# A change to a kernel

A Trainium2 kernel in raw Bass. Each change is traced through the code before it is run; then its result is given, and at the end why.

## The inputs

From the reference program:

~~~python
kernel_name = 'mk_adj_preln_d2_adj_128_7fbbe4'
~~~

The reference program's inputs, by name, type and shape:

~~~text
x: float32 [16, 1024, 128]
adj: float32 [16, 1024, 1024]
nodemask: int32 [16, 1024]
L0_gnn_W0: float32 [128, 128]
L0_gnn_b0: float32 [128]
L0_gnn_W1: float32 [128, 128]
L0_gnn_b1: float32 [128]
L0_gnn_W2: float32 [128, 128]
L0_gnn_b2: float32 [128]
L1_gnn_Wr1: float32 [128, 128]
L1_gnn_Wx1: float32 [128, 128]
L1_gnn_b1: float32 [128]
L1_gnn_g1: float32 [128]
L1_gnn_be1: float32 [128]
L1_gnn_Wr2: float32 [128, 128]
L1_gnn_Wx2: float32 [128, 128]
L1_gnn_b2: float32 [128]
L1_gnn_g2: float32 [128]
L1_gnn_be2: float32 [128]
L1_gnn_Wr3: float32 [128, 128]
L1_gnn_Wx3: float32 [128, 128]
L1_gnn_b3: float32 [128]
L1_gnn_g3: float32 [128]
L1_gnn_be3: float32 [128]
L1_gnn_Wl: float32 [384, 128]
L1_gnn_bl: float32 [128]
~~~

## The kernel

This version passes the check below. Parts that the changes do not touch are left out, as marked.

~~~python
from contextlib import ExitStack
import numpy as np
import concourse.bass as bass
from concourse import mybir
F32 = mybir.dt.float32
F32R = mybir.dt.float32r
F16 = mybir.dt.float16
BF16 = mybir.dt.bfloat16
FP8 = mybir.dt.float8e4
U8 = mybir.dt.uint8
I32 = mybir.dt.int32
ALU = mybir.AluOpType
# ... lines 13 to 15 left out
N = 1024
D = 128
NK = 8
# ... lines 19 to 22 left out
Q = 4
# ... lines 24 to 28 left out
def bc(ap, n):
    return ap.unsqueeze(2).to_broadcast([ap.shape[0], ap.shape[1], n])
def blk(k):
    return slice(k * 128, k * 128 + 128)
# ... lines 33 to 36 left out
def over_rows(row):
    return row.unsqueeze(1).to_broadcast([128, NK, 128])
class Scope:
    def __init__(self, nc, ctx, name, bank=None):
        self.nc, self.ctx, self.name, self.bank, self.taken = nc, ctx, name, bank, 0
    def sb(self, name, shape, dt=F32):
        return self.ctx.enter_context(self.nc.sbuf_tensor(f"{self.name}_{name}", shape, dt))
    def ps(self, name, shape, dt=F32):
        return self.ctx.enter_context(self.nc.psum_tensor(f"{self.name}_{name}", shape, dt))
    def sems(self, names):
        names = names.split()
        if self.bank is None:
            return {n: self.ctx.enter_context(self.nc.semaphore(f"{self.name}_{n}")) for n in names}
        first, self.taken = self.taken, self.taken + len(names)
        assert self.taken <= len(self.bank)
        return dict(zip(names, self.bank[first:]))
# ... lines 53 to 56 left out
        if act:
            block.scalar(act)
        if dve:
            block.vector(dve)
        if pool:
            block.gpsimd(pool)
        if sp:
            block.sync(sp)
def clear(e, bank):
    nums = [s.num for s in bank]
    e.sem_clear(range(nums[0], nums[-1] + 1))
def build(nc, A):
    with ExitStack() as top:
        def sb(name, shape, dt=F32):
            return top.enter_context(nc.sbuf_tensor(name, shape, dt))
        C = {}
        C["ident"] = sb("ident", [128, 128])
        C["ident8"] = sb("ident8", [128, 128], FP8)
# ... lines 75 to 82 stand in the diff
        C["flags"] = sb("flags", [128, 128])
        C["flag"] = sb("flag", [128, 1], I32)
        S = {}
        for n in ("x1", "z1", "z2", "ag1", "ag2"):
            S[n] = nc.dram_tensor(f"scr_{n}", [G, 128, N], F32, kind="Internal").ap()
        S["keep"] = nc.dram_tensor("scr_keep", [G, NK, 128, N], U8, kind="Internal").ap()
        C["bank"] = [[top.enter_context(nc.semaphore(f"bank{b}_{i}")) for i in range(BANK)] for b in range(2)]
        C["adj"] = [sb(f"adj{i}", [128, NK, N]) for i in range(2)]
        setup(nc, A, C)
        layer0(nc, A, C, S)
        unsettled = changed(nc, C)
        with nc.If(unsettled > 0):
            dilate_all(nc, A, C, S)
        C["adj"].append(sb("adj2", [128, NK, N]))
        C["onesf"] = sb("onesf", [128, 128])
        C["W"] = sb("W", [128, 12, 128])
        C["rows"] = sb("rows", [128, 10, 128])
        C["cols"] = sb("cols", [128, 6])
# ... lines 101 to 112 left out
def setup(nc, A, C):
    with ExitStack() as ctx:
        P = Scope(nc, ctx, "s", C["bank"][1])
        S = P.sems("mask ident low upper mine fills")
        mi = P.sb("mi", [128, 128], I32)
        t = P.sb("t", [128, 2, 128])
        def sp(e):
            e.dma_start(mi[:], A["mask"]).then_inc(S["mask"], 16)
            e.wait_ge(S["mask"], 16)
        def pool(e):
            e.memset(C["ident"][:], 0.0).then_inc(S["fills"], 1)
            e.memset(t[:, 0, :], 0.0).then_inc(S["fills"], 1)
            e.wait_ge(S["fills"], 1)
            e.affine_select(out=C["ident"][:], in_=C["ident"][:], compare_op=ALU.not_equal, fill=1.0, base=0,
                            pattern=[[-1, 128]], channel_multiplier=1).then_inc(S["ident"], 1)
            e.wait_ge(S["fills"], 2)
            e.affine_select(out=t[:, 0, :], in_=t[:, 0, :], compare_op=ALU.is_ge, fill=1.0, base=0,
                            pattern=[[-1, 128]], channel_multiplier=1).then_inc(S["low"], 1)
            e.wait_ge(S["ident"], 1)
            e.wait_ge(S["low"], 1)
            e.tensor_tensor(t[:, 1, :], t[:, 0, :], C["ident"][:], ALU.add).then_inc(S["upper"], 1)
# ... lines 134 to 149 stand in the diff
            e.tensor_copy(C["tri"][:], t[:, 0, :], saturate=False)
            e.wait_ge(S["upper"], 1)
            e.tensor_scalar(C["U2"][:, 0:128], t[:, 1, :], 2.0, None, ALU.mult)
            e.tensor_scalar(C["UL"][:, 0:128], t[:, 1, :], 2.0, None, ALU.mult)
        run(nc, dve=dve, pool=pool, sp=sp)
def weights(nc, A, C):
    with ExitStack() as ctx:
        P = Scope(nc, ctx, "w")
        S = P.sems("loads")
        def sp(e):
            e.dma_start(C["W"][:], A["W"]).then_inc(S["loads"], 16)
            e.dma_start(C["rows"][:], A["rows"].partition_broadcast(128)).then_inc(S["loads"], 16)
            e.dma_start(C["cols"][:], A["cols"]).then_inc(S["loads"], 16)
            e.wait_ge(S["loads"], 48)
        def dve(e):
            e.memset(C["onesf"][:], 1.0)
            e.tensor_tensor(C["mf2"][:], C["mf"][:], C["mf"][:], ALU.mult)
        run(nc, dve=dve, sp=sp)
def col8(t, g):
    return t[:, g * NK:g * NK + NK]
class DilationPlan:
# ... lines 171 to 200 left out
    def rowload(self):
        self.out.append(("row", self.rows))
        self.signs.append(("sign", self.rows))
# ... lines 204 to 207 left out
    def stage(self, load, odd, step):
        kind, *a = step
        if self.fills and odd:
# ... lines 211 to 238 left out
def layer0_plan():
# ... lines 240 to 248 left out
    lead, total, done, late = 12, 6 * G * NK, 0, []
    at, width = 0.0, sum(s[0] for s in dil.stages)
    agenda = {}
    def put(halves, steps):
        for h, s in zip(halves, steps):
# ... lines 254 to 258 left out
    for idx in range(2 * NK * 3 * G):
# ... lines 260 to 285 left out
        while done < len(dil.stages) and at * (total - lead) < (idx + 1 - lead) * width:
            flush()
            w, *stage = dil.stages[done]
            late += dil.stage(*stage)
            at += w
            done += 1
    flush()
    out += [("posta", 3 * G - 1), ("postb", 3 * G - 1)]
    for w, *stage in dil.stages[done:]:
        out.extend(dil.stage(*stage))
    return out
def round_of(n, r):
    return PER_QUAD * (n // NK) + sum(ROUNDS[:n % NK]) + r
def lows(n, i):
    return (Q * (NK - 1)) * (n // NK) + Q * (n % NK - 1) + i + 1
def ticks(n, r):
    return 9 * round_of(n, r) + n + (1 if r else 0)
def layer0(nc, A, C, S):
    with ExitStack() as ctx:
# ... lines 305 to 311 stand in the diff
        hT = [P.sb(f"hT{i}", [128, N]) for i in range(2)]
        Hr = [P.sb(f"Hr{i}", [128, NK, 128]) for i in range(2)]
        nh = [P.sb(f"nh{i}", [128, N], F32R) for i in range(2)]
        nl = [P.sb(f"nl{i}", [128, N], F32R) for i in range(2)]
        tmp = P.sb("tmp", [128, NK, 128])
        ew = [P.sb(f"ew{i}", [128, 512]) for i in range(3)]
        acc = [P.ps(f"acc{i}", [128, 512]) for i in range(2)]
        cos = [P.ps(f"cos{i}", [128, 512]) for i in range(2)]
        pp = P.ps("pp", [128, NK, 128])
        lnst, lnmv = P.sb("lnst", [128, NK, 6]), P.sb("lnmv", [128, NK, 2])
        lnsd, lnrs = P.sb("lnsd", [128, NK]), P.sb("lnrs", [128, NK])
        ss, s2, s3, rn = (P.sb(n, [128, NK]) for n in ("rnss", "rns2", "rns3", "rnrn"))
        AT = [P.sb(f"AT{i}", [128, NK, N], FP8) for i in range(Q)]
        R = [P.sb(f"R{i}", [128, NK, N], FP8) for i in range(Q)]
        ats = [P.sb(f"ats{i}", [128, 4, 128]) for i in range(2)]
        af = [P.sb(f"af{i}", [128, 512]) for i in range(3)]
        Ab = [P.sb(f"Ab{i}", [128, N], FP8) for i in range(2 * Q)]
        Au = P.sb("Au", [128, 128], FP8)
# ... lines 330 to 338 stand in the diff
        sm = {n: P.sb(f"sm_{n}", [128, Q]) for n in ("t", "sf", "sc", "va", "h", "b", "c", "b2")}
        Dp = P.ps("D", [128, 2, 512])
        mv4 = C["mv"][:].rearrange("p (g k) -> p g k", k=NK)
        plan = layer0_plan()
        def rank(i):
            return Dp[:, i // 2, (i % 2) * 144:(i % 2) * 144 + 144]
        def fill_of(f):
            quad, r = divmod(f, 2 * Q * NK)
            k, r = divmod(r, 2 * Q)
            return quad, k, r // 2, r % 2
        def row_of(r):
            n, c = divmod(r, 2 * Q)
            return n, c // 2, c % 2
        def sp(e):
            clear(e, C["bank"][1])
            e.dma_start(W[:], A["W"][:, 0:3, :]).then_inc(E["w"], 16)
            e.dma_start(rows[:], A["rows"][0:3, :].partition_broadcast(128)).then_inc(E["w"], 16)
            for kind, *a in plan:
                if kind == "adjload":
# ... lines 358 to 360 left out
                    e.dma_start(adj[g % 2][:, k, :], A["adjT"][g, blk(k), :]).then_inc(E[f"adj{g % 2}{k}"], 16)
# ... lines 362 to 379 left out
                elif kind == "fill":
                    f, = a
                    quad, k, i, h = fill_of(f)
                    if f > 1:
                        e.wait_ge(T["at"], f - 1)
                    e.dma_start(ats[h][:], A["adjT"][quad * Q + i][half(h), blk(k)].rearrange(
                        "(q p) n -> p q n", p=128)).then_inc(T[f"ats{h}"], 16)
                elif kind == "row":
                    r, = a
                    n, i, j = row_of(r)
                    if r > 2:
                        e.wait_ge(T["sign"], r - 2)
                    e.dma_start(af[r % 3][:], A["adj"][n // NK * Q + i, blk(n % NK), half(j)]).then_inc(
                        T[f"af{r % 3}"], 16)
                elif kind == "mask":
                    m, = a
                    e.wait_ge(T["kp"], 2 * m + 2)
                    e.dma_start(S["keep"][m // NK, m % NK], kp[m % 2][:].bitcast(U8)).then_inc(T[f"kps{m % 2}"], 16)
            e.wait_ge(E["xs"], 16 * G)
            e.wait_ge(T["kps0"], 16 * G * NK // 2)
            e.wait_ge(T["kps1"], 16 * G * NK // 2)
        def pool(e):
            for kind, *a in plan:
                if kind == "fill":
                    f, = a
                    quad, k, i, h = fill_of(f)
                    e.wait_ge(T[f"ats{h}"], 16 * (f // 2 + 1))
                    if quad:
                        e.wait_ge(T["wd"], 8 * (8 * (quad - 1) + k) + 2 * i + 2)
                    e.tensor_scalar(AT[i][:, 4 * h:4 * h + 4, blk(k)].bitcast(U8), ats[h][:], 0.0, ONE8,
                                    ALU.is_gt, ALU.mult).then_inc(T["at"], 1)
        def pe(e):
            def transposes(src, done):
                for k in range(NK):
                    t = e.transpose(pp[:, k, :], src(k), C["ident"][:])
                t.then_inc(done, 1)
            def count(i, src):
                e.matmul(rank(i)[:, 0:129], src, C["U2"][:, 0:129], start=True, stop=True).then_inc(T["ct"], 1)
            for kind, *a in plan:
# ... lines 419 to 426 left out
                elif kind == "ha":
# ... lines 428 to 436 left out
                    for k in range(NK):
                        t = e.matmul(pp[:, k, :], hT[g % 2][:, blk(k)], W[:, i, :], start=True, stop=True)
# ... lines 439 to 443 left out
                elif kind == "posta":
# ... lines 445 to 447 left out
                    transposes(lambda k: hT[UNITS[u][0] % 2][:, blk(k)], E["tpost"])
                elif kind == "cos":
# ... lines 450 to 456 left out
                    e.matmul(cos[j][:], n[:, blk(k)], n[:, half(j)], start=True, stop=False)
                    e.matmul(cos[j][:], n[:, blk(k)], m[:, half(j)], start=False, stop=False)
                    e.matmul(cos[j][:], m[:, blk(k)], n[:, half(j)], start=False, stop=True).then_inc(E["cos"], 1)
                elif kind == "agg":
                    idx, = a
                    u, k, j = idx // 16, idx % 16 // 2, idx % 2
                    e.wait_ge(E["ew"], idx + 1)
                    if k == 0 and u:
                        e.wait_ge(E["ev"], 2 * (u - 1) + j + 1)
                    e.matmul(acc[j][:], Hr[u % 2][:, k, :], ew[idx % 3][:], start=(k == 0),
                             stop=(k == NK - 1)).then_inc(E["agg"], 1)
                elif kind == "first":
                    n, i = a
                    quad, k = divmod(n, NK)
                    if k:
                        e.wait_ge(T["low"], lows(n, i))
                    else:
                        e.wait_ge(T["at"], 64 * quad + 8 * k + 2 * i + 2)
                        if quad and i == 0:
# ... lines 476 to 482 stand in the diff
                    n, r = a
                    rr = round_of(n, r)
                    for i in range(Q):
                        if i % 2 == 0:
                            e.wait_ge(T["vr"], Q * rr + i + 2)
                        e.wait_ge(T["sd"], Q * rr + i + 1)
                        count(i, Sd[i][(r + 1) % 2][:])
                elif kind == "wide":
                    n, i, j = a
                    k, K = n % NK, ROUNDS[n % NK]
# ... lines 493 to 508 stand in the diff
                    m, = a
                    quad, i, q = m // 32, m % 32 // NK, m % NK
# ... lines 511 to 517 stand in the diff
                            t = e.matmul(Dp[:, j, blk(b)], R[i][:, 4 * j + b, blk(q)], C["ident8"][:],
                                         start=True, stop=True)
                        t.then_inc(T["tr"], 1)
        def act(e):
            for kind, *a in plan:
                if kind == "lna":
                    g, = a
                    e.wait_ge(E["bag"], NK * (g + 1))
                    e.activation(lnsd[:], lnmv[:, :, 1], ACT.Sqrt, bias=C["eps"][:, 0:1]).then_inc(E["lnsd"], 1)
                elif kind == "lnc":
                    g, = a
                    e.wait_ge(E["tln"], g + 1)
                    if g > 1:
                        e.wait_ge(E["tpost"], g - 1)
                    e.activation(hT[g % 2][:], flat2(pp), ACT.Relu).then_inc(E["relu"], 1)
                elif kind == "hb":
                    u, = a
                    H = Hr[u % 2]
                    e.wait_ge(E["hr"], u + 1)
# ... lines 537 to 553 left out
                                 ACT.Relu if UNITS[u][1] < 2 else ACT.Copy).then_inc(E["ev"], 1)
                elif kind == "sign":
                    r, = a
                    n, i, j = row_of(r)
                    e.wait_ge(T[f"af{r % 3}"], 16 * (r // 3 + 1))
                    if n > 1:
                        e.wait_ge(T["rw"], 8 * (n - 2) + 2 * i + 2)
                    e.activation(Ab[Q * (n % 2) + i][:, half(j)], af[r % 3][:], ACT.Sign,
                                 saturate=False).then_inc(T["sign"], 1)
                elif kind == "rule":
                    n, r = a
                    e.wait_ge(T["ru"], ticks(n, r) + (10 if r == 0 else 9))
                    for i in range(Q):
                        e.activation(vr[:, i, :], rank(i)[:, 0:128], ACT.Abs, bias=sm["b2"][:, i:i + 1],
                                     scale=sm["sc"][:, i:i + 1]).then_inc(T["vr"], 1)
                elif kind == "wide":
                    n, i, j = a
                    c = 8 * n + 2 * i + j
# ... lines 572 to 587 stand in the diff
            base0 = base[:].rearrange("p b i c -> p (b i) c")[:, :, 0]
            for kind, *a in plan:
                if kind == "lna":
                    g, = a
                    x = xt if g == 1 else tmp
                    if g == 1:
                        e.wait_ge(E["xld"], 16)
                    else:
                        e.wait_ge(E["xl"], 16 * max(g, 1))
                    for k in range(NK):
                        e.bn_stats(lnst[:, k, :], x[:, k, :]).then_inc(E["bst"], 1)
                    for k in range(NK):
                        e.wait_ge(E["bst"], NK * g + k + 1)
                        e.bn_aggr(lnmv[:, k, :], lnst[:, k, :]).then_inc(E["bag"], 1)
                elif kind == "lnb":
                    g, = a
                    x = xt if g == 1 else tmp
                    e.wait_ge(E["lnsd"], g + 1)
# ... lines 606 to 609 left out
                    for k in range(NK):
                        t = e.tensor_scalar(tmp[:, k, :], x[:, k, :], lnmv[:, k, 0:1], lnrs[:, k:k + 1],
                                            ALU.subtract, ALU.mult)
# ... lines 613 to 625 left out
                elif kind == "hd":
# ... lines 627 to 630 left out
                    e.tensor_tensor(tmp[:], Hr[u % 2][:], bc(rn[:], 128), ALU.mult).then_inc(E["vn"], 1)
                elif kind == "ho":
                    u, = a
                    e.wait_ge(E["nh"], u + 1)
                    e.tensor_tensor(nl[u % 2][:], flat2(pp), nh[u % 2][:].bitcast(F32), ALU.subtract).then_inc(E["nl"], 1)
# ... lines 636 to 648 left out
                elif kind == "start":
                    n, i = a
                    quad, k = divmod(n, NK)
                    ab = Ab[Q * (n % 2) + i]
                    e.wait_ge(T["at"], 64 * quad + 8 * k + 2 * i + 2)
                    if n and i == 0:
                        e.wait_ge(T["rw"], 8 * n)
                    if k:
                        e.tensor_tensor(AT[i][:, 0:k, blk(k)], AT[i][:, 0:k, blk(k)], R[i][:, 0:k, blk(k)],
                                        ALU.is_gt, saturate=False).then_inc(T["low"], 1)
                    e.wait_ge(T["sign"], 8 * n + 2 * i + 2)
                    if i:
                        e.wait_ge(T["x"], Q * n + i)
                    e.scalar_tensor_tensor(Au[:], ab[:, blk(k)], 0.0, C["tri"][:], ALU.max, ALU.mult,
                                           saturate=False).then_inc(T["au"], 1)
                    e.wait_ge(T["au"], Q * n + i + 1)
                    e.scalar_tensor_tensor(X[i][:], AT[i][:, k, blk(k)], 2.0, Au[:], ALU.mult, ALU.subtract,
                                           saturate=False).then_inc(T["x"], 1)
                elif kind == "rule":
                    n, r = a
                    t0, g0, k = ticks(n, r), n // NK * Q, n % NK
                    mv = mv4[:, g0:g0 + Q, k]
                    e.wait_ge(T["ct"], Q * (round_of(n, r) + 1))
# ... lines 672 to 678 stand in the diff
                    e.wait_ge(T["ru"], t0 + 1)
                    e.tensor_scalar(sm["t"][:], flat4, 0.5, 0.5, ALU.add, ALU.mult).then_inc(T["ru"], 1)
                    e.scalar_tensor_tensor(sm["sc"][:], flat4, 10.5, mv, ALU.is_gt, ALU.mult).then_inc(T["ru"], 1)
                    e.scalar_tensor_tensor(sm["va"][:], flat4, 1.5, mv, ALU.is_gt, ALU.mult).then_inc(T["ru"], 1)
                    e.wait_ge(T["ru"], t0 + 2)
                    e.tensor_scalar(sm["sf"][:], sm["t"][:], MAGIC, MAGIC, ALU.add, ALU.subtract).then_inc(T["ru"], 1)
                    e.wait_ge(T["ru"], t0 + 3)
                    e.tensor_tensor(sm["c"][:], sm["sc"][:], base0, ALU.mult).then_inc(T["ru"], 1)
                    e.wait_ge(T["ru"], t0 + 4)
                    e.scalar_tensor_tensor(sm["h"][:], sm["sc"][:], -4.0, sm["va"][:], ALU.mult, ALU.add).then_inc(T["ru"], 1)
                    e.wait_ge(T["ru"], t0 + 7)
                    e.tensor_tensor(sm["b"][:], sm["sf"][:], sm["h"][:], ALU.mult).then_inc(T["ru"], 1)
                    e.wait_ge(T["ru"], t0 + 8)
                    e.tensor_tensor(sm["b2"][:], sm["b"][:], sm["c"][:], ALU.add).then_inc(T["ru"], 1)
                elif kind == "drop":
                    n, r = a
                    rr = round_of(n, r)
                    if r == 0:
                        e.wait_ge(T["x"], Q * n + Q)
                        if n:
                            e.wait_ge(T["v8"], Q * n)
                    for i in range(Q):
                        e.wait_ge(T["vr"], Q * rr + i + 1)
                        e.scalar_tensor_tensor(Sd[i][(r + 1) % 2][:], vr[:, i, :], sm["sf"][:, i:i + 1], X[i][:],
                                               ALU.is_equal, ALU.is_lt, saturate=False).then_inc(T["sd"], 1)
                elif kind == "check":
                    n, = a
                    rr = round_of(n, ROUNDS[n % NK] - 1)
                    for i in range(Q):
                        c = (n // NK * Q + i) * NK + n % NK
                        if i == 0:
                            e.wait_ge(T["sd"], Q * rr + Q)
                        else:
# ... lines 712 to 717 stand in the diff
                    e.wait_ge(T["av"], c + 1)
                    if quad and k == 0:
                        e.wait_ge(T["kp"], 64 * quad)
                    e.scalar_tensor_tensor(R[i][:, k, half(j)], v[c % 3][:], sm["sf"][:, i:i + 1],
                                           Ab[Q * (n % 2) + i][:, half(j)], ALU.not_equal, ALU.is_lt,
                                           saturate=False).then_inc(T["rw"], 1)
                elif kind == "mask":
                    m, = a
                    quad, i, q = m // 32, m % 32 // NK, m % NK
                    if m > 1:
                        e.wait_ge(T[f"kps{m % 2}"], 16 * (m // 2))
                    for j in range(2):
                        e.wait_ge(T["tr"], 2 * m + j + 1)
                        e.scalar_tensor_tensor(kp[m % 2][:, half(j)], Dp[:, j, :], 0.5, R[i][:, q, half(j)],
                                               ALU.is_lt, ALU.is_gt, saturate=False).then_inc(T["kp"], 1)
        run(nc, pe, act, dve, pool, sp)
def changed(nc, C):
    with ExitStack() as ctx:
        P = Scope(nc, ctx, "n")
        S = P.sems("sums total")
# ... lines 738 to 748 left out
def dilate_all(nc, A, C, S):
    with ExitStack() as ctx:
        P = Scope(nc, ctx, "g", C["bank"][1])
        E = P.sems("load at sign low x rank rule vr sd wd av b1 row tr kp")
        mi, mf, mv = P.sb("mi", [128, NK], I32), P.sb("mf", [128, NK]), P.sb("mv", [128, NK])
        AT, R = P.sb("AT", [128, NK, N], FP8), P.sb("R", [128, NK, N], FP8)
        ats, af = P.sb("ats", [128, NK, 128]), P.sb("af", [128, N])
        Ab, Au, X = P.sb("Ab", [128, N], FP8), P.sb("Au", [128, 128], FP8), P.sb("X", [128, 128], FP8)
        Sd, kp = P.sb("Sd", [128, 128], FP8), P.sb("kp", [128, N], FP8)
        base, cnt, b1 = P.sb("base", [128, 2]), P.sb("cnt", [128, 1]), P.sb("b1", [128, 1])
        vr, v = P.sb("vr", [128, 128], F16), P.sb("v", [128, N], F16)
        sm = {n: P.sb(f"sm_{n}", [128, 1]) for n in ("t", "sf", "sc", "va", "h", "b", "c", "b2")}
        Dp = P.ps("D", [128, 2, 512])
# ... lines 762 to 766 left out
        def rule(e, k, t0):
            m = mv[:, k:k + 1]
            e.tensor_tensor(cnt[:], Dp[:, 0, 128:129], base[:, 1:2], ALU.add).then_inc(E["rule"], 1)
            e.wait_ge(E["rule"], t0 + 1)
            e.tensor_scalar(sm["t"][:], cnt[:], 0.5, 0.5, ALU.add, ALU.mult).then_inc(E["rule"], 1)
            e.scalar_tensor_tensor(sm["sc"][:], cnt[:], 10.5, m, ALU.is_gt, ALU.mult).then_inc(E["rule"], 1)
            e.scalar_tensor_tensor(sm["va"][:], cnt[:], 1.5, m, ALU.is_gt, ALU.mult).then_inc(E["rule"], 1)
            e.wait_ge(E["rule"], t0 + 4)
            e.tensor_scalar(sm["sf"][:], sm["t"][:], MAGIC, MAGIC, ALU.add, ALU.subtract).then_inc(E["rule"], 1)
            e.tensor_tensor(sm["c"][:], sm["sc"][:], base[:, 0:1], ALU.mult).then_inc(E["rule"], 1)
            e.scalar_tensor_tensor(sm["h"][:], sm["sc"][:], -4.0, sm["va"][:], ALU.mult, ALU.add).then_inc(E["rule"], 1)
            e.wait_ge(E["rule"], t0 + 7)
            e.tensor_tensor(sm["b"][:], sm["sf"][:], sm["h"][:], ALU.mult).then_inc(E["rule"], 1)
            e.wait_ge(E["rule"], t0 + 8)
            e.tensor_tensor(sm["b2"][:], sm["b"][:], sm["c"][:], ALU.add).then_inc(E["rule"], 1)
        def removed(e):
            e.wait_ge(E["vr"], 1)
            e.scalar_tensor_tensor(Sd[:], vr[:], sm["sf"][:, 0:1], X[:], ALU.is_equal, ALU.is_lt,
                                   saturate=False).then_inc(E["sd"], 1)
        def ranks(e):
            e.activation(vr[:], Dp[:, 0, 0:128], ACT.Abs, bias=sm["b2"][:, 0:1],
                         scale=sm["sc"][:, 0:1]).then_inc(E["vr"], 1)
        def recount(e):
            e.wait_ge(E["sd"], 1)
            e.matmul(Dp[:, 0, 0:129], Sd[:], C["U2"][:, 0:129], start=True, stop=True).then_inc(E["rank"], 1)
        with nc.Fori(0, G) as g:
            def graph(t):
                return t[bass.ds(g, 1)]
            def prepare(k):
                def sp(e):
                    if k == 0:
                        e.dma_start(mi[:], A["mask"][:, bass.ds(g * NK, NK)]).then_inc(E["load"], 16)
                    e.dma_start(ats[:], graph(A["adjT"]).rearrange("o n m -> (o n) m")[:, blk(k)].rearrange(
                        "(q p) n -> p q n", p=128)).then_inc(E["load"], 16)
                    e.dma_start(af[:], graph(A["adj"]).rearrange("o n m -> (o n) m")[blk(k), :]).then_inc(E["load"], 16)
                    e.wait_ge(E["load"], 48 if k == 0 else 32)
                def pool(e):
                    e.wait_ge(E["load"], 48 if k == 0 else 32)
                    e.tensor_scalar(AT[:, :, blk(k)].bitcast(U8), ats[:], 0.0, ONE8, ALU.is_gt,
                                    ALU.mult).then_inc(E["at"], 1)
                def act(e):
                    e.wait_ge(E["load"], 48 if k == 0 else 32)
                    e.activation(Ab[:], af[:], ACT.Sign, saturate=False).then_inc(E["sign"], 1)
                def dve(e):
                    if k == 0:
                        e.wait_ge(E["load"], 48)
                        e.tensor_copy(mf[:], mi[:]).then_inc(E["low"], 1)
                        e.wait_ge(E["low"], 1)
                        e.tensor_scalar(mv[:], mf[:], 0.0, None, ALU.not_equal)
                stage(act=act, dve=dve, pool=pool, sp=sp)
            def start(k):
                others = [q for q in range(NK) if q != k]
# ... lines 819 to 825 stand in the diff
                    recount(e)
                def act(e):
                    e.wait_ge(E["rule"], 10)
                    ranks(e)
                def dve(e):
                    if k:
                        e.tensor_tensor(AT[:, 0:k, blk(k)], AT[:, 0:k, blk(k)], R[:, 0:k, blk(k)], ALU.is_gt,
                                        saturate=False)
                    e.scalar_tensor_tensor(Au[:], Ab[:, blk(k)], 0.0, C["tri"][:], ALU.max, ALU.mult,
                                           saturate=False).then_inc(E["low"], 1)
                    e.wait_ge(E["low"], 1)
                    e.scalar_tensor_tensor(X[:], AT[:, k, blk(k)], 2.0, Au[:], ALU.mult, ALU.subtract,
                                           saturate=False).then_inc(E["x"], 1)
                    e.wait_ge(E["rank"], 1)
                    e.tensor_copy(base[:], Dp[:, 0, 132:134]).then_inc(E["rule"], 1)
                    e.wait_ge(E["x"], 1)
                    e.wait_ge(E["rule"], 1)
                    rule(e, k, 1)
# ... lines 844 to 855 left out
            def wide(k):
                def pe(e):
                    for j in range(2):
                        for q in range(4 * j, 4 * j + 4):
                            t = e.matmul(Dp[:, j, q * 128 - j * 512:512], Sd[:] if q == k else AT[:, q, blk(k)],
                                         C["UL"][:, 0:512 - (q * 128 - j * 512)], start=(q == 4 * j),
                                         stop=(q == 4 * j + 3), skip_group_check=True)
                        t.then_inc(E["wd"], 1)
                def act(e):
                    e.wait_ge(E["wd"], 1)
                    e.activation(b1[:], Dp[:, 0, 511:512], ACT.Identity, bias=sm["b"][:, 0:1],
                                 scale=sm["sc"][:, 0:1]).then_inc(E["b1"], 1)
                    e.activation(v[:, half(0)], Dp[:, 0, :], ACT.Abs, bias=sm["b"][:, 0:1],
                                 scale=sm["sc"][:, 0:1]).then_inc(E["av"], 1)
                    e.wait_ge(E["wd"], 2)
                    e.wait_ge(E["b1"], 1)
                    e.activation(v[:, half(1)], Dp[:, 1, :], ACT.Abs, bias=b1[:, 0:1],
                                 scale=sm["sc"][:, 0:1]).then_inc(E["av"], 1)
                def dve(e):
                    for j in range(2):
                        e.wait_ge(E["av"], j + 1)
                        e.scalar_tensor_tensor(R[:, k, half(j)], v[:, half(j)], sm["sf"][:, 0:1], Ab[:, half(j)],
                                               ALU.not_equal, ALU.is_lt, saturate=False).then_inc(E["row"], 1)
                stage(pe=pe, act=act, dve=dve)
            def mask(q):
                def pe(e):
                    for j in range(2):
                        for b in range(4):
                            t = e.matmul(Dp[:, j, blk(b)], R[:, 4 * j + b, blk(q)], C["ident8"][:], start=True, stop=True)
                        t.then_inc(E["tr"], 1)
                def dve(e):
                    for j in range(2):
                        e.wait_ge(E["tr"], j + 1)
                        e.scalar_tensor_tensor(kp[:, half(j)], Dp[:, j, :], 0.5, R[:, q, half(j)], ALU.is_lt,
                                               ALU.is_gt, saturate=False).then_inc(E["kp"], 1)
                def sp(e):
                    e.wait_ge(E["kp"], 2)
                    e.dma_start(graph(S["keep"])[:, q].rearrange("o p n -> (o p) n"),
                                kp[:].bitcast(U8)).then_inc(E["load"], 16)
# ... lines 895 to 906 left out
def fold(P, C, stats, l):
    E = P.sems("f_ag f_sd f_rs f_s f_ms f_t f_tb f_pv")
    ag, sd, rs, ms = P.sb("ag", [128, 2]), P.sb("bsd", [128, 1]), P.sb("brs", [128, 1]), P.sb("bms", [128, 1])
# ... lines 910 to 915 left out
    def act(e):
        e.wait_ge(E["f_ag"], 1)
        e.activation(sd[:], ag[:, 1:2], ACT.Sqrt, bias=C["eps"][:, 0:1]).then_inc(E["f_sd"], 1)
    def dve(e, stats_done, count):
# ... lines 920 to 922 left out
        e.reciprocal(rs[:], sd[:]).then_inc(E["f_rs"], 1)
# ... lines 924 to 928 left out
        e.tensor_tensor(t, C["cols"][:, 2 * l - 1:2 * l], ms[:], ALU.subtract).then_inc(E["f_t"], 1)
# ... lines 930 to 936 left out
def layer1_first(nc, A, C, S):
    with ExitStack() as ctx:
        P = Scope(nc, ctx, "b", C["bank"][1])
        E = P.sems("x0 x1 kp0 kp1 " + " ".join(f"adj{s}{c}" for s in range(3) for c in range(4))
# ... lines 941 to 943 left out
        kp = [P.sb(f"kp{i}", [128, NK, N], FP8) for i in range(2)]
# ... lines 945 to 964 left out
        def sp(e):
            def load(n):
# ... lines 967 to 971 left out
                e.dma_start(kp[n % 2][:].bitcast(U8), S["keep"][ORDER[n]].rearrange("k p n -> p k n")).then_inc(
                    E[f"kp{n % 2}"], 16)
# ... lines 974 to 995 left out
        def pe(e):
# ... lines 997 to 1006 left out
            for n in range(G + 1):
# ... lines 1008 to 1023 left out
                if n < G:
# ... lines 1025 to 1027 left out
                    for k in range(NK):
                        t = e.matmul(dp[:, k:k + 1], dsum[n % 2][:, blk(k)], C["onesf"][:, 0:1], start=True, stop=True)
# ... lines 1030 to 1032 left out
                    for k in range(NK):
                        t = e.matmul(p1[:, k, :], aT[:, blk(k)], C["W"][:, 3, :], start=True, stop=True)
# ... lines 1035 to 1037 left out
                    for k in range(NK):
                        t = e.matmul(p2[:, k, :], hT[:, blk(k)], C["W"][:, 4, :], start=True, stop=True)
                    t.then_inc(E["pr2"], 1)
            fold_pe(e)
        def act(e):
            def ln(n):
                e.wait_ge(E["bag"], NK * (n + 1))
                e.activation(lnsd[:], lnmv[:, :, 1], ACT.Sqrt, bias=C["eps"][:, 0:1]).then_inc(E["lnsd"], 1)
# ... lines 1046 to 1050 left out
            for n in range(G + 1):
# ... lines 1052 to 1075 left out
                if n < G:
# ... lines 1077 to 1085 left out
                    for k in range(NK):
                        t = e.activation(z[n % 2][:, k, :], o[n % 2][:, k, :], ACT.Relu, scale=rm[:, k:k + 1])
                    t.then_inc(E["zr"], 1)
            fold_act(e)
        def dve(e):
            def prep(n):
                xb, b, c = x[n % 2], adj[n % 3], kp[n % 2]
# ... lines 1093 to 1101 left out
                for k in range(NK):
                    t = e.tensor_scalar(xb[:, k, :], xb[:, k, :], lnmv[:, k, 0:1], lnrs[:, k:k + 1],
                                        ALU.subtract, ALU.mult)
                t.then_inc(E["lnr"], 1)
                e.wait_ge(E[f"kp{n % 2}"], 16 * (n // 2 + 1))
# ... lines 1107 to 1159 left out
def layer1_second(nc, A, C, S):
    with ExitStack() as ctx:
        P = Scope(nc, ctx, "c2", C["bank"][0])
        E = P.sems("zi0 zi1 zi2 ai0 ai1 ai2 kp0 kp1 kp2 " + " ".join(f"adj{s}{c}" for s in range(3) for c in range(4))
                   + " na mkd mkp ag ev tz zt bs zst0 zst1 a2st0 a2st1 pr1 pr2 c f f2 sq cl nrm rn rm zr")
        adj = C["adj"]
        kp = [P.sb(f"kp{i}", [128, NK, N], FP8) for i in range(3)]
# ... lines 1167 to 1182 left out
        def sp(e):
            def load(p):
# ... lines 1185 to 1191 left out
                if p > 2:
# ... lines 1193 to 1195 left out
                    e.dma_start(kp[s][:].bitcast(U8), S["keep"][g].rearrange("k p n -> p k n")).then_inc(E[f"kp{s}"], 16)
# ... lines 1197 to 1215 left out
        def pe(e):
            for p in range(G + 1):
# ... lines 1218 to 1224 left out
                if p < G:
# ... lines 1226 to 1228 left out
                    for k in range(NK):
                        t = e.matmul(p1[:, k, :], ai[slot(p)][:, blk(k)], C["W"][:, 5, :], start=True, stop=True)
# ... lines 1231 to 1234 left out
                    for k in range(NK):
                        t = e.matmul(p2[:, k, :], zi[slot(p)][:, blk(k)], C["W"][:, 6, :], start=True, stop=True)
# ... lines 1237 to 1250 left out
        def act(e):
            def norm(p):
                e.wait_ge(E[f"zi{slot(p)}"], 16 * (p // 3 + 1))
                e.activation(zi[slot(p)][:], zi[slot(p)][:], ACT.Identity, bias=C["t"][:, 0:1],
                             scale=C["s"][:, 0:1]).then_inc(E["na"], 1)
            norm(0)
            for p in range(G + 1):
# ... lines 1258 to 1264 left out
                if p < G:
# ... lines 1266 to 1274 left out
                    for k in range(NK):
                        t = e.activation(z[p % 2][:, k, :], o[p % 2][:, k, :], ACT.Relu, scale=rm[:, k:k + 1])
# ... lines 1277 to 1287 left out
        def dve(e):
            for p in range(G + 1):
# ... lines 1290 to 1294 left out
                if p < G:
# ... lines 1296 to 1317 left out
                    if p > 2:
                        s = slot(p)
                        e.wait_ge(E[f"kp{s}"], 16 * (p // 3))
                        for q in range(HALF):
                            if q % 2 == 0:
                                e.wait_ge(E[f"adj{s}{q // 2}"], 16 * (p // 3))
                            e.tensor_tensor(adj[s][:, q, :], adj[s][:, q, :], kp[s][:, q, :], ALU.mult).then_inc(E["mkd"], 1)
            fold_dve(e, E["bs"], 2 * G)
        def pool(e):
            for p in range(3, G):
                s = slot(p)
                e.wait_ge(E[f"kp{s}"], 16 * (p // 3))
                for q in range(HALF, NK):
                    if q % 2 == 0:
                        e.wait_ge(E[f"adj{s}{q // 2}"], 16 * (p // 3))
                    e.tensor_tensor(adj[s][:, q, :], adj[s][:, q, :], kp[s][:, q, :], ALU.mult).then_inc(E["mkp"], 1)
        run(nc, pe, act, dve, pool, sp)
def layer1_third(nc, A, C, S):
    with ExitStack() as ctx:
        P = Scope(nc, ctx, "c3", C["bank"][1])
        E = P.sems("zi0 zi1 zi2 ai0 ai1 ai2 yi0 yi1 xi0 xi1 nz ny tz zt bs pr1 pr2 py c f sq cl nrm rn rm zr"
                   " pb tb px out kbias krow ones tr rho")
# ... lines 1340 to 1350 left out
        p1, p2, py, pt = (P.ps(n, [128, NK, 128]) for n in ("p1", "p2", "py", "pt"))
# ... lines 1352 to 1367 left out
        def pe(e):
# ... lines 1369 to 1374 left out
            def turn_rho(n):
# ... lines 1376 to 1379 left out
                e.transpose(pt[0:NK, 0, :], C["rho"][:, n, :], C["ident"][:]).then_inc(E["tr"], 1)
            turn_rho(0)
            for n in range(G):
# ... lines 1383 to 1392 left out
                for k in range(NK):
                    t = e.matmul(p2[:, k, :], zi[s][:, blk(k)], C["W"][:, 8, :], start=False, stop=True,
# ... lines 1395 to 1399 left out
                for k in range(NK):
                    t = e.matmul(p1[:, k, :], ai[s][:, blk(k)], C["W"][:, 7, :], start=True, stop=True)
# ... lines 1402 to 1407 left out
                for k in range(NK):
                    e.matmul(py[:, k, :], yi[n % 2][:, blk(k)], C["W"][:, 9, :], start=True, stop=False,
                             skip_group_check=True)
                    t = e.matmul(py[:, k, :], zi[s][:, blk(k)], C["W"][:, 10, :], start=False, stop=True,
# ... lines 1412 to 1417 left out
        def act(e):
# ... lines 1419 to 1421 left out
            def rho(n):
                e.wait_ge(E["tr"], n + 1)
# ... lines 1424 to 1429 left out
            for n in range(G):
# ... lines 1431 to 1446 left out
                for k in range(NK):
                    t = e.activation(zb[:, k, :], ob[:, k, :], ACT.Relu, scale=rm[:, k:k + 1])
# ... lines 1449 to 1451 left out
        def dve(e):
# ... lines 1453 to 1459 left out
            e.tensor_copy(krow[:], C["rows"][0:NK + 1, 5, :].unsqueeze(1).to_broadcast([NK + 1, NK, 128])).then_inc(
                E["kbias"], 1)
            e.wait_ge(E["kbias"], 1)
            e.tensor_tensor(krow[0:NK], C["rows"][0:NK, 6, :].unsqueeze(1).to_broadcast([NK, NK, 128]),
                            bc(C["ident"][0:NK, 0:NK], 128), ALU.mult).then_inc(E["krow"], 1)
# ... lines 1465 to 1489 left out
        def pool(e):
# ... lines 1491 to 1498 left out
            for n in range(G):
# ... lines 1500 to 1503 left out
                e.tensor_tensor(tb[:], over_rows(C["rows"][:, 9, :]), bc(col8(C["mf"], n), 128),
# ... lines 1505 to 1509 left out
def final(nc, A, C, S):
    with ExitStack() as ctx:
        P = Scope(nc, ctx, "f", C["bank"][0])
        E = P.sems("h p add out")
# ... lines 1514 to 1519 left out
        def pe(e):
            for g in range(G):
# ... lines 1522 to 1524 left out
                for k in range(NK):
                    t = e.matmul(pp[g % 4][:, k, :], C["z3"][g][:, blk(k)], C["W"][:, 11, :], start=True, stop=True)
                t.then_inc(E["p"], 1)
        def act(e):
            for g in range(G):
                e.activation(C["z3"][g], C["z3"][g], ACT.Identity, bias=C["t"][:, 2:3],
                             scale=C["s"][:, 2:3]).then_inc(E["h"], 1)
        def dve(e):
            for g in range(G):
                e.wait_ge(E["p"], g + 1)
                for k in range(NK):
                    t = e.scalar_tensor_tensor(C["part"][g][:, blk(k)], pp[g % 4][:, k, :],
                                               C["mf2"][:, g * NK + k:g * NK + k + 1], C["part"][g][:, blk(k)],
# ... lines 1538 to 1543 left out
    I = {k: np.asarray(v) for k, v in inputs.items()}
# ... lines 1545 to 1571 left out
~~~

## The check

Each version is built for the chip and then run in the instruction-level simulator with its race detector on. The run must end, and the outputs must be finite and agree with the reference within bounds. A version can fail by a data race, a semaphore race, a deadlock, NaN or inf, wrong values, a read of memory that it has not written, or a refusal by the build. The simulator fills memory that was never written with NaN and refuses most reads of bytes that still belong to an earlier tile.

## Change 1, to the kernel above

~~~diff
--- before.py
+++ after.py
@@ -75,8 +75,7 @@
         C["tri"] = sb("tri", [128, 128], FP8)
         C["U2"] = sb("U2", [128, 132], BF16)
         C["UL"] = sb("UL", [128, 512], BF16)
-        C["two1"] = sb("two1", [128, 2], BF16)
-        C["zero1"] = sb("zero1", [128, 2], BF16)
+        C["steps"] = sb("steps", [128, 2, NK, 6], BF16)
         C["eps"] = sb("eps", [128, 1])
         C["mf"] = sb("mf", [128, 128])
         C["mv"] = sb("mv", [128, 128])
@@ -134,16 +133,17 @@
         def dve(e):
             e.memset(C["eps"][:], 1e-5)
             e.memset(C["flags"][:], 0.0)
-            e.memset(C["zero1"][:], 0.0)
-            e.memset(C["two1"][:], 2.0)
+            e.memset(C["steps"][:], 0.0)
             e.memset(C["U2"][:], 1.0)
             e.memset(C["UL"][:], 2.0).then_inc(S["mine"], 1)
             e.wait_ge(S["mask"], 16)
             e.tensor_copy(C["mf"][:], mi[:]).then_inc(S["mine"], 1)
             e.wait_ge(S["mine"], 2)
             e.tensor_scalar(C["mv"][:], C["mf"][:], 0.0, None, ALU.not_equal)
-            e.memset(C["two1"][:, 1:2], 1.0)
-            e.memset(C["zero1"][:, 1:2], 1.0)
+            e.memset(C["steps"][:, 1, :, 0], 2.0)
+            e.memset(C["steps"][:, :, :, 1], 1.0)
+            for g in range(1, 4):
+                e.memset(C["steps"][:, :, 0:2 * g, 1 + g], 2.0)
             e.wait_ge(S["ident"], 1)
             e.tensor_copy(C["ident8"][:], C["ident"][:], saturate=False)
             e.wait_ge(S["low"], 1)
@@ -305,7 +305,7 @@
         P = Scope(nc, ctx, "a", C["bank"][0])
         E = P.sems("w xl xld xs tln relu ph hr sq cl nrm rn vn tnh nh nl cos ew agg ev tpost xadd "
                    "bst bag lnsd lnrs lnr " + " ".join(f"adj{i}{k}" for i in range(2) for k in range(NK)))
-        T = P.sems("ats0 ats1 at af0 af1 af2 sign low au x ct ru vr sd v8 wd av b1 rw tr kp kps0 kps1")
+        T = P.sems("ats0 ats1 at af0 af1 af2 sign low au x ct ru vr sd v8 wd av wb rw tr kp kps0 kps1")
         W, rows = P.sb("W", [128, 3, 128]), P.sb("rows", [128, 3, 128])
         adj = C["adj"]
         xt = P.sb("x", [128, NK, 128])
@@ -330,9 +330,9 @@
         X = [P.sb(f"X{i}", [128, 128], FP8) for i in range(Q)]
         Sd = [[P.sb(f"Sd{i}{j}", [128, 128], FP8) for j in range(2)] for i in range(Q)]
         v8 = P.sb("v8", [128, 128], FP8)
-        base = P.sb("base", [128, 2, 2, 2])
+        base = P.sb("base", [128, 2, 2, 5])
+        wb = P.sb("wb", [128, Q, 4])
         cnt = P.sb("cnt", [128, 2, 2])
-        b1 = P.sb("b1", [128, Q])
         vr = P.sb("vr", [128, Q, 128], F16)
         v = [P.sb(f"v{i}", [128, 512], F16) for i in range(3)]
         kp = [P.sb(f"kp{i}", [128, N], FP8) for i in range(2)]
@@ -476,7 +476,7 @@
                             e.wait_ge(T["kp"], 64 * quad)
                     others = [q for q in range(NK) if q != k]
                     for q in others:
-                        e.matmul(rank(i)[:, 132:134], AT[i][:, q, blk(k)], (C["two1"] if q < k else C["zero1"])[:],
+                        e.matmul(rank(i)[:, 132:137], AT[i][:, q, blk(k)], C["steps"][:, 1 if q < k else 0, q, 0:5],
                                  start=(q == others[0]), stop=(q == others[-1]))
                     count(i, AT[i][:, k, blk(k)])
                 elif kind == "again":
@@ -493,16 +493,15 @@
                     rr = round_of(n, K - 1)
                     if i == 0:
                         e.wait_ge(T["vr"], Q * rr + (2 if j == 0 else 4))
-                    elif j == 0:
-                        e.wait_ge(T["b1"], Q * n + i)
                     else:
-                        e.wait_ge(T["av"], 8 * n + 2 * i)
+                        e.wait_ge(T["av"], 8 * n + 2 * i - 1 + j)
                     if j == 0:
                         e.wait_ge(T["sd"], Q * rr + i + 1)
                     for q in range(4 * j, 4 * j + 4):
-                        t = e.matmul(Dp[:, j, q * 128 - j * 512:512],
+                        odd, end = q % 2, (q // 2 + 1) * 256 - j * 512
+                        t = e.matmul(Dp[:, j, q * 128 - j * 512:end],
                                      Sd[i][K % 2][:] if q == k else AT[i][:, q, blk(k)],
-                                     C["UL"][:, 0:512 - (q * 128 - j * 512)], start=(q == 4 * j),
+                                     C["UL"][:, 0:128 if odd else 256], start=(q == 4 * j),
                                      stop=(q == 4 * j + 3), skip_group_check=True)
                     t.then_inc(T["wd"], 1)
                 elif kind == "mask":
@@ -511,7 +510,6 @@
                     for j in range(2):
                         if m % 32 == 0:
                             e.wait_ge(T["rw"], 64 * (quad + 1))
-                            e.wait_ge(T["b1"], Q * NK * (quad + 1))
                         else:
                             e.wait_ge(T["kp"], 2 * (m - 1) + j + 1)
                         for b in range(4):
@@ -572,16 +570,12 @@
                     e.wait_ge(T["wd"], c + 1)
                     if c > 2:
                         e.wait_ge(T["rw"], c - 2)
-                    if j:
-                        e.wait_ge(T["b1"], Q * n + i + 1)
-                    e.activation(v[c % 3][:], Dp[:, j, :], ACT.Abs,
-                                 bias=b1[:, i:i + 1] if j else sm["b"][:, i:i + 1],
-                                 scale=sm["sc"][:, i:i + 1]).then_inc(T["av"], 1)
-                    if j == 0:
-                        if n:
-                            e.wait_ge(T["av"], 8 * (n - 1) + 2 * i + 2)
-                        e.activation(b1[:, i:i + 1], Dp[:, 0, 511:512], ACT.Identity, bias=sm["b"][:, i:i + 1],
-                                     scale=sm["sc"][:, i:i + 1]).then_inc(T["b1"], 1)
+                    if i == 0 and j == 0:
+                        e.wait_ge(T["wb"], 4 * (n + 1))
+                    for g in range(2):
+                        t = e.activation(v[c % 3][:, g * 256:g * 256 + 256], Dp[:, j, g * 256:g * 256 + 256], ACT.Abs,
+                                         bias=wb[:, i, 2 * j + g:2 * j + g + 1], scale=sm["sc"][:, i:i + 1])
+                    t.then_inc(T["av"], 1)
         def dve(e):
             Dv = Dp[:, :, 0:288].rearrange("p b (i c) -> p b i c", c=144)
             flat4 = cnt[:].rearrange("p b i -> p (b i)")
@@ -672,7 +666,7 @@
                     if r == 0:
                         if n:
                             e.wait_ge(T["rw"], 8 * n)
-                        e.tensor_copy(base[:], Dv[:, :, :, 132:134]).then_inc(T["ru"], 1)
+                        e.tensor_copy(base[:], Dv[:, :, :, 132:137]).then_inc(T["ru"], 1)
                         t0 += 1
                         e.wait_ge(T["ru"], t0)
                     e.tensor_tensor(cnt[:], Dv[:, :, :, 128], base[:, :, :, 1], ALU.add).then_inc(T["ru"], 1)
@@ -712,6 +706,20 @@
                             e.wait_ge(T["v8"], Q * n + i)
                         e.scalar_tensor_tensor(v8[:], Sd[i][0][:], 1.0, Sd[i][1][:], ALU.mult, ALU.not_equal,
                                                accum_out=C["flags"][:, c:c + 1], saturate=False).then_inc(T["v8"], 1)
+                    flat_base = base[:].rearrange("p b i c -> p (b i) c")
+                    suffix, t0 = (n % NK) // 2 + 1, 4 * n
+                    e.tensor_tensor(wb[:, :, 0], flat4, flat_base[:, :, 1], ALU.subtract).then_inc(T["wb"], 1)
+                    e.wait_ge(T["wb"], t0 + 1)
+                    if suffix < 4:
+                        e.scalar_tensor_tensor(flat_base[:, :, 1 + suffix:5], wb[:, :, 0:1].to_broadcast([128, Q, 4 - suffix]),
+                                               2.0, flat_base[:, :, 1 + suffix:5], ALU.mult, ALU.add).then_inc(T["wb"], 1)
+                        e.wait_ge(T["wb"], t0 + 2)
+                        e.tensor_tensor(wb[:, :, 1:4], flat_base[:, :, 2:5], bc(sm["sc"][:], 3), ALU.mult).then_inc(T["wb"], 1)
+                    else:
+                        e.tensor_tensor(wb[:, :, 1:4], flat_base[:, :, 2:5], bc(sm["sc"][:], 3), ALU.mult).then_inc(T["wb"], 2)
+                    e.wait_ge(T["wb"], t0 + 3)
+                    e.memset(wb[:, :, 0], 0.0)
+                    e.tensor_tensor(wb[:, :, 0:4], wb[:, :, 0:4], bc(sm["b"][:], 4), ALU.add).then_inc(T["wb"], 1)
                 elif kind == "row_out":
                     n, i, j = a
                     c, quad, k = 8 * n + 2 * i + j, n // NK, n % NK
@@ -819,7 +827,7 @@
                 def pe(e):
                     e.wait_ge(E["low"], 1)
                     for q in others:
-                        e.matmul(Dp[:, 0, 132:134], AT[:, q, blk(k)], (C["two1"] if q < k else C["zero1"])[:],
+                        e.matmul(Dp[:, 0, 132:134], AT[:, q, blk(k)], C["steps"][:, 1 if q < k else 0, q, 0:2],
                                  start=(q == others[0]), stop=(q == others[-1]))
                     e.matmul(Dp[:, 0, 0:129], AT[:, k, blk(k)], C["U2"][:, 0:129], start=True,
                              stop=True).then_inc(E["rank"], 1)
~~~

### Trace

1. The hunks in order.
 - `C["two1"]`, `C["zero1"]` are replaced by `C["steps"]` [128,2,8,6] BF16.
 - Setup fills `steps` on DVE: zero everywhere, then column 0, column 1 and columns 2 to 4.
 - Semaphore name `b1` becomes `wb`.
 - `base` grows to [128,2,2,5], `wb` [128,4,4] arrives, tile `b1` goes.
 - PE "first" writes rank columns 132:137 with `steps[..., 0:5]`.
 - PE "wide" waits on `av` only and writes 256-column groups.
 - PE "mask" loses its `b1` wait.
 - ACT "wide" becomes two 256-column activations with bias `wb`, after `T["wb"] >= 4(n+1)`.
 - The DVE rule copies 132:137.
 - DVE "check" gains a chain computing `wb`.
 - `dilate_all` reads `steps[..., 0:2]`.

2. Steps fill. The zeroing memset precedes `e.memset(C["UL"][:], 2.0).then_inc(S["mine"], 1)`, and `wait_ge(S["mine"], 2)` needs that increment, so the later memsets follow on one FIFO engine behind it. Do they overlap one another? Column 0 (half 1), column 1 (both halves), and columns 2, 3, 4 for q<2, q<4, q<6 are disjoint. Nothing is left unordered here.

3. Old values. For q<k the pair is [2,1], as `two1` was; for q>k it is [0,1], as `zero1` was. `dilate_all` therefore gets the same numbers from the new name.

4. PSUM columns. `rank(1)` starts at 144, so 144+137=281 lies below the 288 that `Dv` views. The `start` of `count` clears bits, not data, so columns 132:137 survive until the copy. The copy's shape [128,2,2,5] equals that of `base`.

5. Wide matmuls, j=0. q=0 writes 0:256 with start, q=1 writes 128:256, q=2 writes 256:512, q=3 writes 384:512. Does q=2, without start, add to stale data? The Trainium skill's PSUM page states that a first matmul clears the whole 2 KiB bank's bits in the quadrants it writes; q=2 meets clear bits and overwrites. For j=1, q=4: end = 3·256−512 = 256; q=6: end = 512. Widths 256 and 128 match the `UL` slices.

6. Bias arithmetic. Group g needs twice the counts of blocks q<2g. `steps` column 1+g gives that without q=k, and column 1+g is wanted for k<2g, that is g >= k//2+1 = `suffix`. The slice `1 + suffix:5` covers exactly those. For k=0, suffix=1: columns 2:5; k=4, suffix=3: column 4; k=6, suffix=4: none. `wb[:, :, 0]` is cnt minus `base[...,1]`, the diagonal count. That count predates the last drop, but the check compares both `Sd` sets and a difference sends the run to `dilate_all`. Values agree.

7. PE and ACT waits. For i>0, j=0: `av >= 8n+2i-1` is the completion of ACT (i−1, 0), which freed bank 0; for j=1, 8n+2i is that of (i−1, 1). The removed `b1` read no longer exists. Mask's remaining `rw >= 64(quad+1)` implies every `av`, since each row_out waits `av`. Of ACT's two activations only the second increments, and ACT is FIFO. The v slot is freed by `rw >= c-2`.

8. Semaphore totals. Per n: subtract +1, STT +1, multiply +1, add +1 = 4; with suffix 4: 1+2+1 = 4. ACT's 4(n+1) is met by the final add. n=0 ends at 4, n=1 starts at t0=4. At n=6 the multiply carries 2, taking 25 to 27, as `wait_ge(T["wb"], t0 + 3)` wants.

9. Could wide wait on a check placed after row_out? The plan order is in lines left out; no guess is made.

10. Chain, n=0. Subtract writes `wb[:,:,0]`, and `wait 1` precedes the STT that reads it. STT writes base, and `wait 2` precedes the multiply. Multiply writes `wb[:,:,1:4]`, and `wait 3` follows. So far each read after a write has its wait. Next:
 `e.memset(wb[:, :, 0], 0.0)`
 `e.tensor_tensor(wb[:, :, 0:4], wb[:, :, 0:4], bc(sm["b"][:], 4), ALU.add)`
 The memset carries no increment, and no wait stands between them. The add reads and rewrites column 0 of all four rows, the bytes the memset writes. Does DVE issue order close it? The Trainium skill's Vector-engine page says the drain does not make a same-engine read-after-write safe: with no semaphore between, the next instruction was measured reading stale data. The wait for t0+3 comes before the memset and covers only what DVE issued up to the multiply. So both a read and an overwrite of column 0 are unordered with the memset.

11. Would something else separate the pair? No instruction lies between them. The kernel's other small chains wait at each link, as `wait_ge(T["ru"], t0 + 8)` before `b2`, or `T["v8"]` before `v8` is rewritten. This pair executes in every check, first at n=0. If stale, column 0 would carry the diagonal count into group 0's bias, giving wrong rows.

12. Cross-n reuse. ACT reads `wb` for n; the check of n+1 writes it after the rule's `rw >= 8(n+1)`, which implies all `av` of n. The same chain orders the final add of n before the subtract of n+1, and the refill of `base` follows `wb >= t0+3` on DVE. These hold.

13. Operands: all new DVE inputs are fp32 SBUF tiles starting at partition 0, legal. Growth is about 0.3 KiB per partition.

14. Ranking. The unordered memset and add in "check" occur on every schedule, at the first check, before any output is compared. A stale value would be the consequence, but the detector should meet the access pair first. A deadlock through plan order has no printed support. The forecast is a data race on `wb[:, :, 0]`.

Verdict before the run: it fails with a data race (chance of passing: 7 in 100).

### Result

The version failed with a data race.

~~~text
RaceCondition: Single-core race (core 0)
READ(a_wb) without proper synchronization with prior op WRITE(a_wb) which is DVE instruction #159, but this READ is only synchronized with DVE instructions through #158.
Prior Instruction I-14724 : DVE Memset wait:S[bank0_60]>=3 out=[dt.float32@a_wb_set:[[16, 128], [4, 4]]] mode=Const constant=0 
Current Instruction I-14725 : DVE TensorTensor out=[dt.float32@a_wb_set:[[16, 128], [1, 16]]] in=[dt.float32@a_wb_set:[[16, 128], [1, 16]], dt.float32@a_sm_b_set:[[4, 128], [1, 4], [0, 4]]] op=AluOpType.add  update:S[bank0_60]++1
~~~

## Trying a fix

Step 10 found this fault. READ(a_wb) is I-14725, the add over `wb[:, :, 0:4]`; its prior write is I-14724, DVE #159, the memset of column 0. The `>=3` wait belongs to the memset, so DVE is covered only through #158. The memset needs its own increment and wait, making five counts per n.

~~~diff
--- before.py
+++ after.py
@@ -572,5 +572,5 @@
                         e.wait_ge(T["rw"], c - 2)
                     if i == 0 and j == 0:
-                        e.wait_ge(T["wb"], 4 * (n + 1))
+                        e.wait_ge(T["wb"], 5 * (n + 1))
                     for g in range(2):
                         t = e.activation(v[c % 3][:, g * 256:g * 256 + 256], Dp[:, j, g * 256:g * 256 + 256], ACT.Abs,
@@ -708,5 +708,5 @@
                                                accum_out=C["flags"][:, c:c + 1], saturate=False).then_inc(T["v8"], 1)
                     flat_base = base[:].rearrange("p b i c -> p (b i) c")
-                    suffix, t0 = (n % NK) // 2 + 1, 4 * n
+                    suffix, t0 = (n % NK) // 2 + 1, 5 * n
                     e.tensor_tensor(wb[:, :, 0], flat4, flat_base[:, :, 1], ALU.subtract).then_inc(T["wb"], 1)
                     e.wait_ge(T["wb"], t0 + 1)
@@ -719,5 +719,6 @@
                         e.tensor_tensor(wb[:, :, 1:4], flat_base[:, :, 2:5], bc(sm["sc"][:], 3), ALU.mult).then_inc(T["wb"], 2)
                     e.wait_ge(T["wb"], t0 + 3)
-                    e.memset(wb[:, :, 0], 0.0)
+                    e.memset(wb[:, :, 0], 0.0).then_inc(T["wb"], 1)
+                    e.wait_ge(T["wb"], t0 + 4)
                     e.tensor_tensor(wb[:, :, 0:4], wb[:, :, 0:4], bc(sm["b"][:], 4), ALU.add).then_inc(T["wb"], 1)
                 elif kind == "row_out":
~~~

The add now starts after the memset has completed. Each check adds five: 1+1+1+1+1, or 1+2+1+1 when `suffix` is 4, so `t0 = 5 * n` and ACT's `5 * (n + 1)` agree. No storage is added. Remaining risks are the increment of 2, first reached at n=6, and a likely but unprinted plan order that places check before wide. The other links already wait, so a pass is expected. Chance of passing: 84 in 100.

The patched version passed the check.

The run confirms that the memset's own increment and wait close the race, and that five counts per check balance, the increment of 2 at n=6 included; the patched version was not run on a chip. The patch cures the fault and keeps the whole change. It gives up only the overlap of the memset with the add. The forecast's order of check before wide rests on left-out plan lines, as it says.

## Why change 1 failed

The deciding rule is in the message and in the Trainium skill's Vector engine page: same-engine order does not make a read after a write safe. Before the change, one activation wrote each `b1` column with its own increment, and `T["b1"]` was awaited before the read.

A chip could be harmed: that page reports measured stale reads with no semaphore between consecutive DVE ops, though this pair is not run there.

The trace in hindsight. Step 10 decided it. Step 1's "waits on `av` only" is too broad, since "wide" keeps its `vr` wait for i == 0 and its `sd` wait for j == 0. Recounting the semaphore totals in step 8 (1+1+1+1 and 1+2+1) and the `av` thresholds in step 7 gives the same numbers. Step 9 left the plan order open because its lines are left out. The patched version keeps the `av` waits in "wide", still waits there for the check's last `wb` increment, now `5 * (n + 1)`, and ran to its end, so that doubt closes for the simulator. The trace named no second fault, and the run showed none.

To carry over. When a change adds a small chain of DVE instructions on one tile, check every pair that touches the same bytes, at least one of them writing, for an explicit drain between them or a wait before the second that counts, directly or through a chain of other engines' waits, an increment of the first or of a compute instruction behind it in the same queue, as the increment on the `UL` memset covers the zeroing of `steps` in setup. A memset slipped in after the last wait is not covered by it.
